# A change to a kernel

A Trainium2 kernel in raw Bass. Each change is traced through the code before it is run; then its result is given, and at the end why.

## The inputs

From the reference program:

~~~python
kernel_name = 'mk_sandwich_d2_jaxref_r8_1a3faf'
~~~

The reference program's inputs, by name, type and shape:

~~~text
L0_attn_x: float32 [1, 2048, 128]
L0_attn_WQ: float32 [128, 128]
L0_attn_WK: float32 [128, 128]
L0_attn_WV: float32 [128, 128]
L0_attn_WO: float32 [128, 128]
L0_ffn_fast_b: float32 [16, 16]
L0_ffn_w_fc: float32 [512, 128]
L0_ffn_w_proj: float32 [128, 512]
L0_ffn_u: float32 [512, 16]
L0_ffn_v: float32 [16, 128]
L0_ffn_gate: float32 []
L1_attn_W_in: float32 [512, 128]
L1_attn_conv_w: float32 [256, 1, 4]
L1_attn_conv_b: float32 [256]
L1_attn_W_x: float32 [96, 256]
L1_attn_W_dt: float32 [256, 64]
L1_attn_b_dt: float32 [256]
L1_attn_A_log: float32 [256, 16]
L1_attn_D_param: float32 [256]
L1_attn_W_out: float32 [128, 256]
L1_ffn_W: float32 [128, 128]
L1_ffn_b: float32 [128]
L1_ffn_lora_down: float32 [4, 100]
L1_ffn_lora_up: float32 [50, 4]
L1_ffn_down_aux: float32 [100, 128]
L1_ffn_up_aux: float32 [128, 50]
~~~

## The kernel

This version passes the check below. Parts that the changes do not touch are left out, as marked.

~~~python
from contextlib import ExitStack
import numpy as np
import concourse.bass as bass
from concourse import mybir
ALU = mybir.AluOpType
ACT = mybir.ActivationFunctionType
AX = mybir.AxisListType
F32 = mybir.dt.float32
BF16 = mybir.dt.bfloat16
I32 = mybir.dt.int32
P = 128
S = 2048
D = 128
HEADS, DK = 16, 8
TILES = S // P
CW = 512
CHUNKS = S // CW
TPC = CW // P
# ... lines 19 to 23 left out
HALVES = DI // P
# ... lines 25 to 29 left out
SPLIT_Q = (0, 0, 1, 1, 0, 2)
SPLIT_K = (0, 1, 0, 1, 2, 0)
ROWS = ROUND * DK
HALF = 64
NORMS = 8
# ... lines 35 to 37 left out
PAIRS = GROUPS // 2
SUBS = 32 // CPG
def build(nc, a):
    ctx = ExitStack()
    with ctx:
        def sb(name, shape, dt=F32):
            return ctx.enter_context(nc.sbuf_tensor(name, shape, dt))
        def sem(name):
            return ctx.enter_context(nc.semaphore(name))
        banks = ctx.enter_context(nc.psum_tensor("bank", [P, 8, CW], F32))
        bank = [banks[:, i, :] for i in range(8)]
# ... lines 49 to 53 left out
        xn = sb("xn", [P, 2, TPC, D])
        xT = sb("xT", [P, 4 + S])
        xTc = [xT[:, 4 + CW * c:4 + CW * (c + 1)] for c in range(CHUNKS)]
        stats = sb("stats", [P, 2 * TILES, 6])
        moments = sb("moments", [P, NORMS * TILES, 2])
        lnvar = sb("lnvar", [P, NORMS * TILES])
        rstd = sb("rstd", [P, NORMS * TILES])
        nrm = sb("nrm", [P, 2, TPC, D])
# ... lines 62 to 79 left out
        sub = xT[:, 4:].rearrange("p (i e) -> p i e", e=D)
        xc = arena_q[:, 0:4096].rearrange("p (h t) -> p h t", h=2)
        sz = arena_q[:, 4096:8192].rearrange("p (h t) -> p h t", h=2)
# ... lines 83 to 85 left out
        NB, NH, NHC = 2, 2, 4
        bu_ring = [ring[:, i:i + 2, :] for i in (0, 2)]
        h_ring = [ring[:, i:i + 2, :] for i in (4, 6)]
        hc_ring = [ring[:, i:i + 2, :] for i in (8, 10, 12, 14)]
# ... lines 90 to 97 left out
        ident = sb("ident", [P, P])
# ... lines 99 to 101 left out
        squares = sb("squares", [P, 3 * TILES])
        ones = sb("ones", [P, P])
# ... lines 104 to 107 left out
        gather = sb("gather", [P, SUBS, 32])
# ... lines 109 to 113 left out
        w_v = sb("w_v", [RANK, D])
# ... lines 115 to 125 left out
        w_l = probs[:, 1, 0, 0:D]
        b_l = sb("b_l", [1, D])
        l_down = sb("l_down", [LR, DDIM])
        l_up = sb("l_up", [UDIM, LR])
        d_aux = probs[0:DDIM, 1, 0, D:2 * D]
        u_aux = probs[:, 1, 0, 2 * D:2 * D + UDIM]
        tern_fc = attn[:, 0, :, :]
        tern_pj = attn[:, 1, :, :].rearrange("p i e -> p (i e)")
        tmp_w = nrm[:, :, :, :].rearrange("p a i e -> p a (i e)")
        scl = sb("scl", [P, 3, HT + 1])
        fcT = sb("fcT", [P, HIDDEN])
        pjT = sb("pjT", [P, HT, D])
        uT = probs[0:RANK, 1, 1, :]
        fbT = probs[0:RANK, 1, 2, 0:RANK]
        q1 = probs[0:RANK, 1, 2, D:2 * D]
# ... lines 141 to 145 left out
        woutT = sb("woutT", [P, HALVES, D])
# ... lines 147 to 151 left out
        uaT = probs[0:UDIM, 1, 2, 2 * D:3 * D]
        r1 = probs[0:LR, 1, 2, 3 * D:4 * D]
        r2 = probs[0:UDIM, 1, 3, 0:D]
        wlT = sb("wlT", [P, D])
# ... lines 156 to 158 left out
        y_a, y_b = probs[:, 0, 0:2, :], probs[:, 0, 2, :]
# ... lines 160 to 164 left out
        eps_col = sb("eps_col", [P, 1])
        h_last, h_next = sb("h_last", [P, 1]), sb("h_next", [P, 1])
        two_ones = float(np.array([0x3F803F80], np.uint32).view(np.float32)[0])
        def q_bank(c, m):
            return bank[(1 if c % 2 == 0 else 4) + m]
        def prep_bank(n):
            return bank[6 + n % 2]
        dxc_ps = banks[:, 0:2, :]
        y_ps = bank[6]
# ... lines 174 to 179 stand in the diff
            c, r = divmod(m, GROUPS)
            hf, r = divmod(r, GROUPS // HALVES)
            return c, hf, r % 4, r // 4
        bc_rows = nc.dram_tensor("bc_rows", (2 * NST, S), F32, kind="Internal").ap()
        scratch = nc.dram_tensor("split_parts", (2, 3, P, S), BF16, kind="Internal").ap()
        x_in = [sem(f"x_in{c}") for c in range(CHUNKS)]
        wqkv_in, weights_in = sem("wqkv_in"), sem("weights_in")
        N_WEIGHTS = 22
        PREP_SLOTS = 11
        consts = sem("consts")
        stats_of = [sem(f"stats{k}") for k in range(8)]
        moments_of = [sem(f"moments{k}") for k in range(8)]
        lnvar_of = [sem(f"lnvar{k}") for k in range(8)]
        rstd_of = [sem(f"rstd{k}") for k in range(8)]
        dve_step = sem("dve_step")
        act_step = sem("act_step")
        xn_done = [sem(f"xn_done{k}") for k in range(4)]
        xT_ps = [sem(f"xT_ps{k}") for k in range(4)]
        xT_done = [sem(f"xT_done{k}") for k in range(4)]
# ... lines 199 to 210 left out
        x1_done, x2_done, x3_done, x4_done = (sem(f"x{i}_done") for i in range(1, 5))
        fc_ps, relu_done, relu2_done, pj_ps = sem("fc_ps"), sem("relu_done"), sem("relu2_done"), sem("pj_ps")
        pre_ps, silu_done = sem("pre_ps"), sem("silu_done")
        dtl_ps, dtl_done, bc_kept = sem("dtl_ps"), sem("dtl_done"), sem("bc_kept")
        bc_in = [sem(f"bc_in{c}") for c in range(CHUNKS)]
        dt_ps, sp_a_done, sp_exp, sp_ln, delta_done, dxc_done = (sem(n) for n in ("dt_ps", "sp_a_done", "sp_exp", "sp_ln", "delta_done", "dxc_done"))
        bt_ps, diag_done, bm_ps, bnd_b_done, bnd_abs, bnd_exp, bnd_done = (sem(n) for n in ("bt_ps", "diag_done", "bm_ps", "bnd_b_done", "bnd_abs", "bnd_exp", "bnd_done"))
        over_done, over_ps, flag_done = sem("over_done"), sem("over_ps"), sem("flag_done")
        delta_ps, dxc_in, decay_done, bu_done, h_done, hc_done, hc_used = (
# ... lines 220 to 226 stand in the diff
        squared = {k: sem(f"squared{k}") for k in (5, 6, 7)}
        nrm_done, x_uncentred = sem("nrm_done"), sem("x_uncentred")
        unit = [(u // QUADS, u % QUADS) for u in range(UNITS)]
        pieces = [[(i, m, g) for g in range(c + 1) for i in range(TPC) for m in range(2)] for c, _ in unit]
        steps = [TPC * (c + 1) for c, _ in unit]
        piece_base = [sum(len(p) for p in pieces[:u]) for u in range(UNITS + 1)]
        step_base = [sum(steps[:u]) for u in range(UNITS + 1)]
        FIRST = 2
# ... lines 235 to 241 left out
        def piece_keys(v, p):
            i, _, g = pieces[v][p]
            return CW if g < unit[v][0] else P * (i + 1)
        def deal_pieces():
# ... lines 246 to 250 left out
            for c, n in zip([c for c, _ in unit], steps):
# ... lines 252 to 254 left out
            at, done = [], 0
            for s in range(STEPS):
                rate = max([(work[n] - work[done]) / (room[t] - room[s]) for t, n in due.items() if t > s] + [0])
                upto = done
                while upto < len(order) and (work[upto + 1] + work[upto]) / 2 - work[done] < rate * (room[s + 1] - room[s]):
                    upto += 1
                upto = max([upto] + [n for t, n in due.items() if t == s + 1])
                at.append(order[done:upto])
                done = upto
# ... lines 264 to 298 left out
        Y_AT, YOUT_AT, SQUARE5, NORM5, ADD5, SQUARE6, NORM6 = 2, 4, 4, 5, 5, 7, 8
        XT3_AT, TAKE3_AT, FIN_AT, SQUARE7, NORM7, ADD7 = 9, 9, 10, 11, 12, 12
        SUM_LAG = 3
        Q = CHUNKS * PAIRS
        block = ctx.enter_context(nc.Block())
        @block.sync
        def _(sp):
            xr = a["L0_attn_x"][0].rearrange("(i p) e -> p i e", p=P)
            for c in range(CHUNKS):
                sp.dma_start(x[:, TPC * c:TPC * (c + 1), :], xr[:, TPC * c:TPC * (c + 1), :]).then_inc(x_in[c], 16)
                if c == 0:
                    for n, w in enumerate(("WQ", "WK", "WV", "WO")):
                        sp.dma_start(w_qkvo[:, n, :], a[f"L0_attn_{w}"]).then_inc(wqkv_in, 16)
            d = lambda dst, src, **k: sp.dma_start(dst, src, **k).then_inc(weights_in, 16)
# ... lines 313 to 322 left out
            d(gate[0:RANK, :], a["L0_ffn_gate"].to_broadcast([RANK, 1]))
# ... lines 324 to 329 left out
            d(b_l[0:1, :], a["L1_ffn_b"].rearrange("(a o) -> a o", a=1))
# ... lines 331 to 334 left out
            def stack_q(c):
                for par in range(2):
                    for t in range(ROUND):
                        src = scratch[0, SPLIT_Q[t]].rearrange("(hp par d) t -> par d hp t", par=2, d=DK)[par]
                        row = HALF * par + DK * t
                        sp.dma_start(qs[row:row + DK, c % 2, :, :], src[:, :, CW * c:CW * (c + 1)]).then_inc(stacked[c], 16)
            def stack_k(c):
                for par in range(2):
                    for t in range(ROUND):
                        src = scratch[1, SPLIT_K[t]].rearrange("(hp par d) t -> par d hp t", par=2, d=DK)[par]
                        row = HALF * par + DK * t
                        sp.dma_start(ks[row:row + DK, :, CW * c:CW * (c + 1)],
                                     src[:, :, CW * c:CW * (c + 1)]).then_inc(stacked[c], 16)
            def store_parts(c):
                for m in range(2):
                    sp.wait_ge(parts_done, 2 * c + m + 1)
                    sp.dma_start(scratch[m, :, :, CW * c:CW * (c + 1)].rearrange("s p t -> p s t"),
                                 parts[:, c % 2, m, :, :]).then_inc(parts_stored[c], 16)
            store_parts(0)
            sp.wait_ge(parts_stored[0], 32)
            sp.wait_ge(pads, 2)
# ... lines 356 to 358 left out
            sp.wait_ge(parts_stored[1], 32)
            stack_q(1)
            stack_k(1)
            for u, (c, quad) in enumerate(unit):
                if u in (4, 6):
                    store_parts(u // 2)
                    sp.wait_ge(parts_stored[u // 2], 32)
                    stack_k(u // 2)
                for c2 in range(2, CHUNKS):
                    if u in next(t for t in turn_at[step_base[QUADS * (c2 - 1)]:] if t)[:1]:
                        sp.wait_ge(sT_ps, 4 * step_base[QUADS * (c2 - 1)])
                        stack_q(c2)
                sp.wait_ge(maxT_done, u + 1)
                for n in range(4):
                    row = HALF * (n % 2) + ROWS
                    sp.dma_start(qs[row:row + 3, c % 2, 2 * quad + n // 2, :],
                                 maxT[3 * n:3 * n + 3, u % 2, :]).then_inc(max_rows[u % 2], 16)
            for c in range(CHUNKS):
                t = slice(CW * c, CW * (c + 1))
                sp.wait_ge(dtl_done, c + 1)
                sp.dma_start(bc_rows[:, t], dtl[DTR:96, c % 2, :]).then_inc(bc_kept, 16)
                sp.wait_ge(bc_kept, 16 * (c + 1))
                for k, dst in enumerate((b_rep, c_rep)):
# ... lines 382 to 391 stand in the diff
                ins.then_inc(consts, 1)
                pool.wait_ge(consts, n)
            chained(nc.gpsimd.memset(ident[:], 1.0), 1)
            chained(nc.gpsimd.affine_select(out=ident[:], in_=ident[:], compare_op=ALU.is_equal, fill=0.0, base=0,
                                            pattern=[[-1, P]], channel_multiplier=1), 2)
            nc.gpsimd.memset(ones[:], 1.0).then_inc(consts, 1)
            nc.gpsimd.memset(xT[:, 0:4], 0.0).then_inc(consts, 1)
            nc.gpsimd.tensor_copy(ident_b[:], ident[:]).then_inc(consts, 1)
            nc.gpsimd.tensor_scalar(centre[:], ident[:], 1.0 / D, None, ALU.subtract).then_inc(consts, 1)
# ... lines 401 to 424 left out
            chained(nc.gpsimd.memset(gather[:], 1.0), 21)
            chained(nc.gpsimd.affine_select(out=gather[:], in_=gather[:], compare_op=ALU.is_ge, fill=0.0, base=0,
                                            pattern=[[P, SUBS], [-NST, 32]], channel_multiplier=1), 22)
            chained(nc.gpsimd.affine_select(out=gather[:], in_=gather[:], compare_op=ALU.is_ge, fill=0.0, base=NST - 1,
                                            pattern=[[-P, SUBS], [NST, 32]], channel_multiplier=-1), 23)
            for u, (c, quad) in enumerate(unit):
                if c and quad == 0:
                    pool.wait_ge(xn_done[0], CHUNKS)
                    for c2 in ((0,), (1,), (2, 3))[c - 1]:
                        for i in range(TPC * c2, TPC * (c2 + 1)):
                            ins = nc.gpsimd.tensor_scalar(x[:, i, :], x[:, i, :], moments[:, i, 0:1], None, ALU.subtract)
                        ins.then_inc(x_centred, 1)
                for j in range(TPC * c, steps[u]):
                    s_ = step_base[u] + j
                    q0 = P * (j - TPC * c)
                    for m in range(2):
                        pool.wait_ge(exp_done, 4 * s_ + 2 * m + 2)
                        now = probs[:, s_ % 3, 2 * m:2 * m + 2, q0:q0 + P]
                        nc.gpsimd.affine_select(out=now, in_=now, compare_op=ALU.is_ge, fill=0.0, base=0,
                                                pattern=[[0, 2], [1, P]], channel_multiplier=-1).then_inc(masked, 1)
            for k in range(ROUNDS):
                if in_round(k, 0):
                    for m in range(HT):
# ... lines 448 to 450 left out
                        nc.gpsimd.tensor_tensor(relu2[:, k % 2, m, :], relu[:, m, :], relu[:, m, :],
                                                ALU.mult).then_inc(relu2_done, 1)
            def clip_input(q):
                b = bu_ring[q % NB]
                pool.wait_ge(bu_done, q + 1)
# ... lines 456 to 458 left out
            for hf in range(HALVES):
                nc.gpsimd.tensor_scalar(d_diag[:, hf, :], ident[:, :], d_par[:, hf:hf + 1], None,
                                        ALU.mult).then_inc(d_ready, 1)
            def gate_y(c, hf):
                now = sz[:, hf, CW * c:CW * (c + 1)]
                n = 2 * c + hf + 1
                pool.wait_ge(y_sum, n)
                nc.gpsimd.tensor_scalar(y_a[:, hf, :], y_a[:, hf, :], 50.0, -50.0, ALU.min, ALU.max).then_inc(y_clip, 1)
                pool.wait_ge(y_clip, n)
                nc.gpsimd.tensor_tensor(now, y_a[:, hf, :], now, ALU.mult).then_inc(y_done, 1)
            def add_normed(c, n, done):
                xs = x[:, TPC * c:TPC * (c + 1), :]
                pool.wait_ge(nrm_done, n)
                nc.gpsimd.tensor_tensor(xs, xs, nrm[:, 0, :, :], ALU.add).then_inc(done, 1)
            def weigh_states(q):
                t = slice(CW * (q // PAIRS), CW * (q // PAIRS + 1))
                pool.wait_ge(h_done, 2 * (q + 1))
                if q >= NHC:
                    pool.wait_ge(hc_used, 2 * (q - NHC + 1))
                c_of_t = c_rep[:, t].rearrange("p (a t) -> p a t", a=1).to_broadcast([P, 2, CW])
                nc.gpsimd.tensor_tensor(hc_ring[q % NHC], h_ring[q % NH], c_of_t, ALU.mult).then_inc(hc_done, 1)
            clip_input(0)
            for q in range(Q):
# ... lines 482 to 484 left out
                if q + 1 < Q:
                    clip_input(q + 1)
                if q + 1 < Q:
                    weigh_states(q)
                if c and i == Y_AT:
                    gate_y(c - 1, 1)
                if i == Y_AT + PAIRS // HALVES:
                    gate_y(c, 0)
                if c and i == ADD5:
# ... lines 494 to 503 stand in the diff
            def transposed_chunk(k, c, src, dst):
                for i in range(TPC):
                    ins = tr(dst[:, P * i:P * (i + 1)], src[:, c % 2, i, :], ident[:, :])
                ins.then_inc(xT_ps[k], 1)
            def qkv(c):
                pe.wait_ge(xn_done[0], c + 1)
                if c:
                    pe.wait_ge(xT_done[0], c)
                transposed_chunk(0, c, xn, bank[0])
                pe.wait_ge(xT_done[0], c + 1)
# ... lines 514 to 519 left out
                mm(q_bank(c, 0), w_qkvo[:, 0, :], xTc[c], start=True, stop=True).then_inc(qkv_ps, 1)
                mm(q_bank(c, 1), w_qkvo[:, 1, :], xTc[c], start=True, stop=True).then_inc(qkv_ps, 1)
                for i in range(TPC):
                    ins = mm(bank[3][:, P * i:P * (i + 1)], xTc[c][:, P * i:P * (i + 1)], w_qkvo[:, 2, :],
                             start=(i == 0), stop=(i == TPC - 1), skip_group_check=True)
# ... lines 525 to 534 left out
            for m in range(HT):
                ins = tr(b0[0:RANK, P * m:P * (m + 1)], w_u[:, m, :], ident[:, :])
            ins.then_inc(prep_pe, 1)
            b1 = slot(1)
            tr(b1[0:RANK, 0:RANK], fb[:, :], ident[0:RANK, 0:RANK])
            tr(b1[0:DDIM, 32:32 + LR], l_down[:, :], ident[0:LR, 0:LR])
            tr(b1[0:LR, 64:64 + UDIM], l_up[:, :], ident[0:UDIM, 0:UDIM])
            tr(b1[:, 2 * P:2 * P + GROUPS], a_rows[:, :], ident[0:GROUPS, 0:GROUPS])
            mm(b1[0:UDIM, P:2 * P], u_aux[:, :], centre[:, :], start=True, stop=True).then_inc(prep_pe, 1)
            b2 = slot(2)
            for i in range(2):
                tr(b2[:, P * i:P * (i + 1)], w_in[:, 2 + i, :], ident[:, :])
            for i in range(2):
                ins = mm(b2[:, 2 * P + P * i:3 * P + P * i], w_out[:, P * i:P * (i + 1)], centre[:, :], start=False,
                         stop=(i == 1), skip_group_check=True)
            ins.then_inc(prep_pe, 1)
            b3 = slot(3)
            for i in range(2):
                tr(b3[:, P * i:P * i + 96], w_x[:, P * i:P * (i + 1)], ident[0:96, 0:96])
            for i in range(2):
                ins = tr(b3[0:DTR, 2 * P + P * i:3 * P + P * i], w_dt[:, i, :], ident[:, :])
# ... lines 556 to 575 left out
            mm(b7[0:LR, P:2 * P], ldT[:, :], d_aux[:, :], start=True, stop=True,
               skip_group_check=True).then_inc(prep_pe, 1)
            b8 = slot(8)
            pe.wait_ge(prep_act, 8)
            mm(b8[0:UDIM, 0:D], luT[:, :], r1[:, :], start=True, stop=True).then_inc(prep_pe, 1)
            b9 = slot(9)
            pe.wait_ge(prep_dve, 3)
            for m in range(HT):
                mm(b9[:, P * m:P * (m + 1)], tern_fc[:, m, :], ident[:, :], start=(m == 0), stop=False,
                   skip_group_check=True)
# ... lines 586 to 591 left out
            mm(b10[:, 0:D], r2[:, :], uaT[:, :], start=False, stop=True).then_inc(prep_pe, 1)
            pe.wait_ge(xT_done[0], CHUNKS)
# ... lines 594 to 641 left out
            def weigh(u, j, part):
# ... lines 643 to 653 left out
                for n in range(4):
                    ins = mm(pv_ps[32 * n:32 * n + 32, lo:hi], vaug[:, j, 4 * quad + n, :],
                             probs[:, s % 3, n, lo:hi], start=(j == 0 and part == 0),
                             stop=(j == steps[u] - 1 and part == 1), tile_position=(0, 32 * n),
                             skip_group_check=True)
# ... lines 659 to 713 left out
            def up_transpose(c):
                pe.wait_ge(xn_done[1], c + 1)
                transposed_chunk(1, c, xn, bank[0])
            def up(c):
                pe.wait_ge(xT_done[1], c + 1)
                for m in range(HT):
                    if HT * c + m >= 2:
                        pe.wait_ge(relu_done, HT * c + m - 1)
                    mm(bank[1 + m % 2], fcT[:, P * m:P * (m + 1)], xTc[c], start=True, stop=True).then_inc(fc_ps, 1)
# ... lines 723 to 731 left out
            def in_projection(c):
                pe.wait_ge(xT_done[2], c + 1)
# ... lines 734 to 741 left out
            def z_projection(c, hf):
                if c and hf == 0:
                    pe.wait_ge(diag_done, c)
                mm(bank[6 + hf], zT[:, P * hf:P * (hf + 1)], xTc[c], start=True, stop=True).then_inc(pre_ps, 1)
            def mamba_transpose(c):
                pe.wait_ge(xn_done[2], c + 1)
# ... lines 748 to 750 left out
            def x_projection(c):
                pe.wait_ge(silu_done, 4 * c + 2)
                pe.wait_ge(xT_done[1], min(c + 4, CHUNKS))
# ... lines 754 to 777 left out
            def spread(dst, src, m):
                c, hf, blk, sub = group_of(m)
                rows = slice(32 * blk, 32 * blk + 32)
                return mm(dst, sel[rows, sub, :], src[rows, hf, CW * c:CW * (c + 1)], start=True, stop=True,
                          tile_position=(32 * blk, 0))
# ... lines 783 to 787 left out
            def spread_dxc(q):
                if q:
                    pe.wait_ge(bu_done, q)
                for i in range(2):
                    spread(dxc_ps[:, i, :], dxc, 2 * q + i).then_inc(dxc_in, 1)
            def spread_both(q):
                if q >= 2:
                    pe.wait_ge(h_done, 2 * (q - 1))
                if q + 1 < Q:
                    pe.wait_ge(bu_done, q + 1)
# ... lines 798 to 800 left out
            def scan_banks_free():
                pe.wait_ge(consts, 23)
                pe.wait_ge(relu_done, HT * CHUNKS)
                pe.wait_ge(xT_done[2], CHUNKS)
# ... lines 805 to 809 left out
            def sum_states(q):
                if q % (PAIRS // HALVES) == 0 and q:
                    pe.wait_ge(y_sum, q // (PAIRS // HALVES))
                if q % (PAIRS // HALVES) == 0:
                    c, hf, _, _ = group_of(2 * q)
                    pe.wait_ge(d_ready, HALVES)
                    mm(y_ps, d_diag[:, hf, :], xc[:, hf, CW * c:CW * (c + 1)], start=True, stop=True)
                pe.wait_ge(hc_done, q + 2)
                for m in range(2 * q, 2 * q + 4):
                    _, _, blk, sub = group_of(m)
                    mm(y_ps[32 * blk:32 * blk + 32, :], gather[:, sub, :], hc_ring[m // 2 % NHC][:, m % 2, :],
                       start=False, stop=(sub == SUBS - 1), tile_position=(0, 32 * blk),
                       skip_group_check=True).then_inc(hc_used, 1)
            def out_projection(c):
                if c:
                    pe.wait_ge(nrm_done, 2 * c)
                for hf in range(HALVES):
                    pe.wait_ge(y_done, 2 * c + hf + 1)
                    for i in range(TPC):
                        t1 = CW * c + P * i
                        ins = mm(tail_ps[:, P * i:P * (i + 1)], sz[:, hf, t1:t1 + P], woutT[:, hf, :],
                                 start=(i == 0 and hf == 0), stop=(hf == HALVES - 1), skip_group_check=True)
                ins.then_inc(yout_ps, 1)
            def last_transpose(c):
                pe.wait_ge(xn_done[3], c + 1)
                transposed_chunk(3, c, xn, tail_ps)
            def last_linear(c):
                pe.wait_ge(xT_done[3], c + 1)
                mm(tail_ps, ones[0:1, :], b_l[:, :].rearrange("p (a e) -> p a e", a=1).to_broadcast([1, TPC, D]),
                   start=True, stop=True)
                for i in range(TPC):
                    ins = mm(tail_ps[:, P * i:P * (i + 1)], xTc[c][:, P * i:P * (i + 1)], wlT[:, :],
                             start=False, stop=True, skip_group_check=True)
                ins.then_inc(fin_ps, 1)
# ... lines 844 to 877 left out
            mm(tail_ps[0:1, 0:1], over[:, :], ones[:, 0:1], start=True, stop=True).then_inc(over_ps, 1)
            pe.wait_ge(flag_done, 1)
            pe.wait_ge(bnd_b_done, 2 * CHUNKS)
            for q in range(Q):
                c, i = divmod(q, PAIRS)
                if q + 1 < Q:
                    spread_both(q + 1)
                if q >= SUM_LAG and q % 2 == 1:
                    sum_states(q - SUM_LAG)
                if c and i == YOUT_AT:
                    out_projection(c - 1)
                if c and i == XT3_AT:
# ... lines 890 to 899 stand in the diff
            def ln_rstd(k, c):
                t = TILES * k + TPC * c
                act.wait_ge(moments_of[k], c + 1)
                f(lnvar[:, t:t + TPC], moments[:, t:t + TPC, 1], ACT.Ln, bias=eps_col[:, 0:1]).then_inc(lnvar_of[k], 1)
                act.wait_ge(lnvar_of[k], c + 1)
                f(rstd[:, t:t + TPC], lnvar[:, t:t + TPC], ACT.Exp, scale=-0.5).then_inc(rstd_of[k], 1)
            def take_xT(k, c, src):
                act.wait_ge(xT_ps[k], c + 1)
                f(xTc[c], src, ACT.Copy).then_inc(xT_done[k], 1)
            def square_tiles(k, c, tile_of):
                for i in range(TPC):
                    n = TILES * (k - 5) + TPC * c + i
                    ins = f(nrm[:, 1, i, :], tile_of(i), ACT.Square, accum_out=squares[:, n:n + 1])
                ins.then_inc(squared[k], 1)
            def tail_tile(i):
                return tail_ps[:, P * i:P * (i + 1)]
            def square_rstd(k, c):
                t = TILES * k + TPC * c
                n = TILES * (k - 5) + TPC * c
                act.wait_ge(squared[k], c + 1)
                f(lnvar[:, t:t + TPC], squares[:, n:n + TPC], ACT.Ln, bias=eps_col[:, 0:1],
                  scale=1.0 / D).then_inc(lnvar_of[k], 1)
                act.wait_ge(lnvar_of[k], c + 1)
                f(rstd[:, t:t + TPC], lnvar[:, t:t + TPC], ACT.Exp, scale=-0.5).then_inc(rstd_of[k], 1)
                act.wait_ge(rstd_of[k], c + 1)
            def finish_on_act(c, i):
                if i == SQUARE5:
                    act.wait_ge(yout_ps, c + 1)
# ... lines 928 to 935 stand in the diff
                        r = TILES * 5 + TPC * c + t
                        ins = f(nrm[:, 0, t, :], tail_tile(t), ACT.Copy, scale=rstd[:, r:r + 1])
                    ins.then_inc(nrm_done, 1)
                if i == SQUARE6:
                    act.wait_ge(x3_done, c + 1)
                    square_tiles(6, c, lambda t: x[:, TPC * c + t, :])
                if i == NORM6:
                    square_rstd(6, c)
                    if c >= 2:
                        act.wait_ge(xT_ps[3], c - 1)
                    for t in range(TPC):
                        r = TILES * 6 + TPC * c + t
                        ins = f(xn[:, c % 2, t, :], x[:, TPC * c + t, :], ACT.Copy, scale=rstd[:, r:r + 1])
                    ins.then_inc(xn_done[3], 1)
                if i == TAKE3_AT:
                    take_xT(3, c, tail_ps)
                if i == SQUARE7:
                    act.wait_ge(fin_ps, c + 1)
# ... lines 954 to 961 stand in the diff
                        ins = f(nrm[:, 0, t, :], tail_tile(t), ACT.Identity, scale=rstd[:, r:r + 1],
                                bias=moments[:, TPC * c + t, 0:1])
                    ins.then_inc(nrm_done, 1)
            nc.scalar.preload_act_table_set("natural_log_exp_and_others")
            act.wait_ge(eps_set, 1)
            for c in range(CHUNKS):
                ln_rstd(0, c)
            def take_qkv(c):
                take_xT(0, c, bank[0])
# ... lines 971 to 977 left out
                f(vaug[:, TPC * c:TPC * (c + 1), :, 0:DK],
                  bank[3].rearrange("p (i h d) -> p i h d", i=TPC, h=HEADS), ACT.Copy).then_inc(v_taken, 1)
# ... lines 980 to 989 left out
            f(neg_a[:, :, :], a_log[:, :, :], ACT.Exp).then_inc(act_step, 1)
# ... lines 991 to 995 left out
            f(neg_ag[:, :], b1[:, 2 * P:2 * P + GROUPS], ACT.Exp)
# ... lines 997 to 1002 left out
            took(f(woutT[:, :, :].rearrange("p h e -> p (h e)"), b2[:, 2 * P:4 * P], ACT.Copy))
# ... lines 1004 to 1017 left out
            f(q1[:, :], prep_bank(7)[0:RANK, 0:D], ACT.Copy, scale=gate[0:RANK, 0:1])
            took(f(r1[:, :], prep_bank(7)[0:LR, P:2 * P], ACT.Copy))
            act.wait_ge(prep_pe, 9)
            took(f(r2[:, :], prep_bank(8)[0:UDIM, 0:D], ACT.Copy))
# ... lines 1022 to 1049 left out
            for u, (c, _) in enumerate(unit):
                for j in range(steps[u]):
                    s_ = step_base[u] + j
                    q0 = max(0, P * (j - TPC * c))
                    for n in range(4):
# ... lines 1055 to 1057 left out
                        f(probs[:, s_ % 3, n, q0:CW], st_bank[(4 * s_ + n) % 3][:, q0:CW],
                          ACT.Exp, scale=DK ** -0.5).then_inc(exp_done, 1)
# ... lines 1060 to 1069 left out
            for k in range(ROUNDS):
                if in_round(k, 0):
# ... lines 1072 to 1075 left out
                    for m in range(HT):
# ... lines 1077 to 1079 left out
                        f(relu[:, m, :], bank[1 + m % 2], ACT.Relu).then_inc(relu_done, 1)
# ... lines 1081 to 1091 left out
                if in_round(k, 3):
                    c = k - 3
                    for hf in range(HALVES):
# ... lines 1095 to 1098 left out
                        f(bnd_a[:, hf, :], delta[:, hf, CW * c:CW * (c + 1)], ACT.Exp,
                          scale=a_max[:, hf:hf + 1]).then_inc(bnd_exp, 1)
# ... lines 1101 to 1106 left out
                if in_round(k, 2):
                    c = k - 2
                    t = slice(CW * c, CW * (c + 1))
                    nc.scalar.preload_act_table_set("silu_and_others")
                    for hf in range(HALVES):
                        act.wait_ge(pre_ps, 4 * c + hf + 1)
                        f(xc[:, hf, t], bank[4 + hf], ACT.Silu, bias=conv_b[:, hf:hf + 1]).then_inc(silu_done, 1)
                    act.wait_ge(pre_ps, 4 * c + 3)
                    f(sz[:, 0, t], bank[6], ACT.Silu).then_inc(silu_done, 1)
# ... lines 1116 to 1120 left out
                    f(dtl[:, c % 2, :], bank[0][0:96, :], ACT.Copy).then_inc(dtl_done, 1)
                    act.wait_ge(pre_ps, 4 * c + 4)
                    f(sz[:, 1, t], bank[7], ACT.Silu).then_inc(silu_done, 1)
                    nc.scalar.preload_act_table_set("natural_log_exp_and_others")
                    for hf in range(HALVES):
                        act.wait_ge(sp_a_done, 2 * c + hf + 1)
                        f(sp_b[:, hf, :], sp_a[:, hf, :], ACT.Exp).then_inc(sp_exp, 1)
                    for hf in range(HALVES):
                        act.wait_ge(sp_exp, 2 * c + hf + 1)
                        f(sp_a[:, hf, :], sp_b[:, hf, :], ACT.Ln, bias=1.0).then_inc(sp_ln, 1)
            def decay(q):
                for m in (2 * q, 2 * q + 1):
                    c, hf, blk, sub = group_of(m)
                    g = GROUPS // HALVES * hf + SUBS * blk + sub
                    act.wait_ge(delta_ps, m + 1)
                    f(decay_bank(m), decay_bank(m), ACT.Exp, scale=neg_ag[:, g:g + 1]).then_inc(decay_done, 1)
            def keep_last(q):
# ... lines 1138 to 1141 left out
                f(carry[:, r:r + 2], h_ring[q % NH][:, :, CW - 1], ACT.Copy).then_inc(carry_done, 1)
            def take_y(c, hf):
                act.wait_ge(hc_used, GROUPS * c + GROUPS // HALVES * (hf + 1))
                if c:
                    act.wait_ge(y_done, 2 * c + hf - 1)
                f(y_a[:, hf, :], y_ps, ACT.Copy).then_inc(y_sum, 1)
            decay(0)
            for q in range(Q):
                c, i = divmod(q, PAIRS)
                if q + 1 < Q:
                    decay(q + 1)
                if c and i == Y_AT:
                    take_y(c - 1, 1)
                if i == Y_AT + PAIRS // HALVES:
                    take_y(c, 0)
                if c:
# ... lines 1158 to 1165 stand in the diff
            step = [0]
            def chained(ins):
                ins.then_inc(dve_step, 1)
                step[0] += 1
                dve.wait_ge(dve_step, step[0])
            def ln_stats(k, c, tile_of):
                t = TILES * k + TPC * c
                for i in range(TPC):
                    ins = v.bn_stats(stats[:, t % (2 * TILES) + i, :], tile_of(i))
                ins.then_inc(stats_of[k], 1)
                dve.wait_ge(stats_of[k], c + 1)
                for i in range(TPC):
                    ins = v.bn_aggr(moments[:, t + i, :], stats[:, t % (2 * TILES) + i, :])
                ins.then_inc(moments_of[k], 1)
            def normalised(k, c, tile_of, out):
                t = TILES * k + TPC * c
                dve.wait_ge(rstd_of[k], c + 1)
                for i in range(TPC):
                    ins = v.tensor_scalar(out[:, c % 2, i, :], tile_of(i), moments[:, t + i, 0:1],
                                          rstd[:, t + i:t + i + 1], ALU.subtract, ALU.mult)
# ... lines 1186 to 1192 left out
            def pre_norm(k, j, c):
                if c >= 2:
                    dve.wait_ge(xT_ps[j], c - 1)
                normalised(k, c, x_tile(c), attn if j == 2 else xn).then_inc(xn_done[j], 1)
            def post_norm(k, c, tile_of, done):
                t = TILES * k + TPC * c
                dve.wait_ge(rstd_of[k], c + 1)
                for i in range(TPC):
                    xs = x[:, TPC * c + i, :]
                    ins = v.scalar_tensor_tensor(xs, tile_of(i), rstd[:, t + i:t + i + 1], xs, ALU.mult, ALU.add)
                ins.then_inc(done, 1)
                dve.wait_ge(done, c + 1)
            v.memset(eps_col[:, :], EPS).then_inc(eps_set, 1)
# ... lines 1206 to 1263 left out
            def piece_max(w_, p):
                c, _ = unit[w_]
# ... lines 1266 to 1283 left out
            def take_heads(u):
# ... lines 1285 to 1290 left out
                v.tensor_tensor(attn[:, c % 2, :, 32 * quad:32 * quad + 32].rearrange("p i (n d) -> p i n d", n=4),
                                o[:, :, :, 0:DK],
                                rsum[:, u % 2, :, :].rearrange("p i (n a) -> p i n a", a=1).to_broadcast([P, TPC, 4, DK]),
                                ALU.mult).then_inc(attn_done, 1)
# ... lines 1295 to 1306 left out
            def centre_rows():
                v.bn_stats(w_stats[:, 0, :], w_qkvo[:, 3, :])
                v.bn_stats(w_stats[0:1, 1, :], b_l[:, :]).then_inc(w_stat, 1)
# ... lines 1310 to 1314 left out
                v.tensor_scalar(b_l[:, :], b_l[:, :], w_mean[0:1, 1, 0:1], None, ALU.subtract).then_inc(w_centred, 1)
# ... lines 1316 to 1334 left out
            def scan_input(q):
# ... lines 1336 to 1342 left out
                v.tensor_tensor(bu_ring[q % NB], dxc_ps, b_of_t, ALU.mult).then_inc(bu_done, 1)
# ... lines 1344 to 1357 left out
            def take_delta(c):
# ... lines 1359 to 1362 left out
                for hf in range(HALVES):
                    t = slice(CW * c, CW * (c + 1))
                    dve.wait_ge(delta_done, 2 * c + hf + 1)
                    v.tensor_tensor(dxc[:, hf, t], delta[:, hf, t], xc[:, hf, t], ALU.mult).then_inc(dxc_done, 1)
            def bound_input(c):
                dve.wait_ge(bm_ps, c + 1)
                for hf in range(HALVES):
                    dve.wait_ge(dxc_done, 2 * c + hf + 1)
                    v.tensor_tensor(bnd_b[:, hf, :], dxc[:, hf, CW * c:CW * (c + 1)], bmax_bank(c),
                                    ALU.mult).then_inc(bnd_b_done, 1)
            def bound_scan(c):
                dve.wait_ge(bnd_abs, 2 * c + HALVES)
                chained(v.tensor_scalar(bnd_h[:, :, :], bnd_h[:, :, :], 10.0, None, ALU.min))
                for hf in range(HALVES):
                    dve.wait_ge(bnd_exp, 2 * c + hf + 1)
                    ins = v.tensor_tensor_scan(bnd_b[:, hf, :], bnd_a[:, hf, :], bnd_h[:, hf, :],
                                               bnd_c[:, hf:hf + 1] if c else 0.0, ALU.mult, ALU.add)
# ... lines 1380 to 1383 left out
            for k in range(ROUNDS):
# ... lines 1385 to 1392 left out
                if in_round(k, 1):
                    dve.wait_ge(pj_ps, k)
                    ln_stats(3, k - 1, ps_tile(bank[3]))
                    post_norm(3, k - 1, ps_tile(bank[3]), x2_done)
# ... lines 1397 to 1412 left out
            v.tensor_copy(over_i[:, :], tail_ps[0:1, 0:1]).then_inc(flag_done, 1)
            dve.wait_ge(flag_done, 1)
            sure = dve.value_load(over_i[0:1, 0:1])
            def ready_for_scan(m):
                q = m // 2
                dve.wait_ge(clip_done, q + 1)
                dve.wait_ge(decay_done, m + 1)
                if q >= NH:
                    dve.wait_ge(hc_done, q - NH + 1)
# ... lines 1422 to 1447 stand in the diff
                    if 2 <= q + 1 < Q:
                        scan_input(q + 1)
                    for m in (2 * q, 2 * q + 1):
# ... lines 1451 to 1463 stand in the diff
            def clipped_scan(m):
                h, dec, bu = h_ring[m // 2 % NH][:, m % 2, :], decay_bank(m), bu_ring[m // 2 % NB][:, m % 2, :]
                dve.drain()
                v.tensor_copy(h_last[:, :], start_of(m))
                dve.drain()
                with dve.Fori(0, CW) as i:
                    v.scalar_tensor_tensor(h_next[:, :], dec[:, bass.ds(i, 1)], h_last[:, 0:1], bu[:, bass.ds(i, 1)],
                                           ALU.mult, ALU.add)
                    dve.drain()
# ... lines 1473 to 1487 left out
def kernel(**inputs):
# ... lines 1489 to 1497 left out
    aps["out"] = nc.dram_tensor("out_x", (1, S, D), F32, kind="ExternalOutput").ap()
    build(nc, aps)
    return run(nc, [arrays], core_ids=[0]).results[0]["out_x"]
~~~

## The check

Each version is built for the chip and then run in the instruction-level simulator with its race detector on. The run must end, and the outputs must be finite and agree with the reference within bounds. A version can fail by a data race, a semaphore race, a deadlock, NaN or inf, wrong values, a read of memory that it has not written, or a refusal by the build. The simulator fills memory that was never written with NaN and refuses most reads of bytes that still belong to an earlier tile. The race detector takes semaphore waits and drains, with what follows from them, as order. Queue order serves between TensorE's matmuls and transposes, except in the row-tile case below; on another engine it does not order a compute instruction's write after an earlier compute instruction's read, whatever the distance. It also counts as data races, when nothing orders them, two engines on one PSUM bank and 32-partition quadrant, reads included; two matmuls from different row tiles of one tiling mode into one bank and quadrant; and two Pool instructions in which different Q7 cores both read or both write the same 16 partitions, the cores being counted from each operand's start partition. A wait on an engine's compute instruction covers its earlier compute instructions. Most reads of SBUF or PSUM bytes last written under another tensor's name are refused, padding included.

## Change 1, to the kernel above

~~~diff
--- before.py
+++ after.py
@@ -174,6 +174,11 @@
         tail_ps = bank[7]
         def bmax_bank(c):
             return bank[1] if c < CHUNKS - 1 else bank[6]
+        LAST, PART = CHUNKS - 1, TPC // 2
+        def part_tiles(g):
+            return [(i, TPC * LAST + i) for i in range(PART * g, PART * (g + 1))]
+        def part_bank(k, g):
+            return bank[2 * k + g]
         def decay_bank(m):
             return bank[2 + m % 4]
         def group_of(m):
@@ -220,7 +225,7 @@
             sem(n) for n in ("delta_ps", "dxc_in", "decay_done", "bu_done", "h_done", "hc_done", "hc_used"))
         y_done, yout_ps, fin_ps, stored = (sem(n) for n in ("y_done", "yout_ps", "fin_ps", "stored"))
         clip_done, carry_set, carry_done, y_sum, y_clip = (sem(n) for n in ("clip_done", "carry_set", "carry_done", "y_sum", "y_clip"))
-        d_ready = sem("d_ready")
+        d_ready, last_weighed = sem("d_ready"), sem("last_weighed")
         eps_set = sem("eps_set")
         masked = sem("masked")
         w_stat, w_centred, x_centred = sem("w_stat"), sem("w_centred"), sem("x_centred")
@@ -382,10 +387,14 @@
                     rows = bc_rows[NST * k:NST * (k + 1), t].rearrange("(a n) t -> a n t", a=1)
                     sp.dma_start(dst[:, t], rows.to_broadcast([CPG, NST, CW])).then_inc(bc_in[c], 16)
             outr = a["out"][0].rearrange("(i p) e -> p i e", p=P)
-            for c in range(CHUNKS):
+            for c in range(LAST):
                 sp.wait_ge(x4_done, c + 1)
                 sp.dma_start(outr[:, TPC * c:TPC * (c + 1), :], x[:, TPC * c:TPC * (c + 1), :]).then_inc(stored, 16)
-            sp.wait_ge(stored, 16 * CHUNKS)
+            for g in range(2):
+                t = TPC * LAST + PART * g
+                sp.wait_ge(x4_done, LAST + g + 1)
+                sp.dma_start(outr[:, t:t + PART, :], x[:, t:t + PART, :]).then_inc(stored, 16)
+            sp.wait_ge(stored, 16 * (LAST + 2))
         @block.gpsimd
         def _(pool):
             def chained(ins, n):
@@ -494,10 +503,11 @@
                     add_normed(c - 1, 2 * (c - 1) + 1, x3_done)
                 if c and i == ADD7:
                     add_normed(c - 1, 2 * (c - 1) + 2, x4_done)
-            pool.wait_ge(xn_done[3], CHUNKS)
-            for i in range(S // P - TPC, S // P):
-                ins = nc.gpsimd.tensor_scalar(x[:, i, :], x[:, i, :], moments[:, i, 0:1], None, ALU.add)
-            ins.then_inc(x_uncentred, 1)
+            for g in range(2):
+                pool.wait_ge(xn_done[3], LAST + g + 1)
+                for _, n in part_tiles(g):
+                    ins = nc.gpsimd.tensor_scalar(x[:, n, :], x[:, n, :], moments[:, n, 0:1], None, ALU.add)
+                ins.then_inc(x_uncentred, 1)
         @block.tensor
         def _(pe):
             mm, tr = pe.matmul, pe.transpose
@@ -890,10 +900,42 @@
                     last_transpose(c - 1)
                 if c and i == FIN_AT:
                     last_linear(c - 1)
-            sum_states(Q - 2)
-            out_projection(CHUNKS - 1)
-            last_transpose(CHUNKS - 1)
-            last_linear(CHUNKS - 1)
+            def last_sums(q):
+                if q < Q - 1:
+                    pe.wait_ge(hc_done, Q - 1)
+                else:
+                    pe.wait_ge(last_weighed, 1)
+                for m in range(2 * q, 2 * q + 2):
+                    _, _, blk, sub = group_of(m)
+                    mm(y_ps[32 * blk:32 * blk + 32, :], gather[:, sub, :], hc_ring[m // 2 % NHC][:, m % 2, :],
+                       start=False, stop=True, tile_position=(0, 32 * blk),
+                       skip_group_check=True).then_inc(hc_used, 1)
+            def last_projection(hf, tiles):
+                for i, n in tiles:
+                    ins = mm(part_bank(0, i // PART)[:, P * i:P * (i + 1)], sz[:, hf, P * n:P * (n + 1)], woutT[:, hf, :],
+                             start=(i % PART == 0 and hf == 0), stop=(hf == HALVES - 1), skip_group_check=True)
+                return ins
+            last_sums(Q - 2)
+            last_sums(Q - 1)
+            pe.wait_ge(y_done, 2 * LAST + 1)
+            last_projection(0, part_tiles(0) + part_tiles(1))
+            for g in range(2):
+                mm(part_bank(2, g)[:, CW // 2 * g:CW // 2 * (g + 1)], ones[0:1, :],
+                   b_l[:, :].rearrange("p (a e) -> p a e", a=1).to_broadcast([1, PART, D]), start=True, stop=True)
+            for g in range(2):
+                pe.wait_ge(y_done, 2 * LAST + g + 2)
+                last_projection(1, part_tiles(g)).then_inc(yout_ps, 1)
+            for g in range(2):
+                pe.wait_ge(xn_done[3], LAST + g + 1)
+                for i, _ in part_tiles(g):
+                    ins = tr(part_bank(1, g)[:, P * i:P * (i + 1)], xn[:, LAST % 2, i, :], ident[:, :])
+                ins.then_inc(xT_ps[3], 1)
+            for g in range(2):
+                pe.wait_ge(xT_done[3], LAST + g + 1)
+                for i, _ in part_tiles(g):
+                    ins = mm(part_bank(2, g)[:, P * i:P * (i + 1)], xTc[LAST][:, P * i:P * (i + 1)], wlT[:, :],
+                             start=False, stop=True, skip_group_check=True)
+                ins.then_inc(fin_ps, 1)
         @block.scalar
         def _(act):
             f = nc.scalar.activation
@@ -928,8 +970,6 @@
                     square_tiles(5, c, tail_tile)
                 if i == NORM5:
                     square_rstd(5, c)
-                    if c == CHUNKS - 1:
-                        return
                     if c:
                         act.wait_ge(x4_done, c)
                     for t in range(TPC):
@@ -954,8 +994,6 @@
                     square_tiles(7, c, tail_tile)
                 if i == NORM7:
                     square_rstd(7, c)
-                    if c == CHUNKS - 1:
-                        return
                     act.wait_ge(x3_done, c + 1)
                     for t in range(TPC):
                         r = TILES * 7 + TPC * c + t
@@ -1158,8 +1196,27 @@
                     finish_on_act(c - 1, i)
                 if c < CHUNKS - 1:
                     keep_last(q)
-            for i in range(SQUARE5, NORM7 + 1):
-                finish_on_act(CHUNKS - 1, i)
+            def last_rstd(k, g, tile_of):
+                for i, n in part_tiles(g):
+                    s = TILES * (k - 5) + n
+                    ins = f(nrm[:, 1, i, :], tile_of(i, n), ACT.Square, accum_out=squares[:, s:s + 1])
+                ins.then_inc(squared[k], 1)
+                n = part_tiles(g)[0][1]
+                s, t = TILES * (k - 5) + n, TILES * k + n
+                act.wait_ge(squared[k], LAST + g + 1)
+                f(lnvar[:, t:t + PART], squares[:, s:s + PART], ACT.Ln, bias=eps_col[:, 0:1],
+                  scale=1.0 / D).then_inc(lnvar_of[k], 1)
+                act.wait_ge(lnvar_of[k], LAST + g + 1)
+                f(rstd[:, t:t + PART], lnvar[:, t:t + PART], ACT.Exp, scale=-0.5).then_inc(rstd_of[k], 1)
+            for g in range(2):
+                act.wait_ge(yout_ps, LAST + g + 1)
+                last_rstd(5, g, lambda i, n: part_bank(0, g)[:, P * i:P * (i + 1)])
+            for g in range(2):
+                act.wait_ge(x3_done, LAST + g + 1)
+                last_rstd(6, g, lambda i, n: x[:, n, :])
+            for g in range(2):
+                act.wait_ge(fin_ps, LAST + g + 1)
+                last_rstd(7, g, lambda i, n: part_bank(2, g)[:, P * i:P * (i + 1)])
         @block.vector
         def _(dve):
             v = nc.vector
@@ -1422,26 +1479,45 @@
                     dve.wait_ge(carry_done, min(q - NH + 1, Q - PAIRS))
             def start_of(m):
                 return carry[:, m % GROUPS:m % GROUPS + 1]
-            def last_clip():
+            def last_gate():
                 dve.wait_ge(hc_used, GROUPS * CHUNKS)
-                v.tensor_scalar(y_b, y_ps, 50.0, -50.0, ALU.min, ALU.max).then_inc(y_clip, 1)
-            def last_gate():
-                now = sz[:, 1, CW * (CHUNKS - 1):]
-                dve.wait_ge(y_clip, 2 * CHUNKS)
-                v.tensor_tensor(now, y_b, now, ALU.mult).then_inc(y_done, 1)
+                for g in range(2):
+                    t = slice(CW // 2 * g, CW // 2 * (g + 1))
+                    now = sz[:, 1, CW * LAST + t.start:CW * LAST + t.stop]
+                    v.tensor_scalar(y_b[:, t], y_ps[:, t], 50.0, -50.0, ALU.min, ALU.max).then_inc(y_clip, 1)
+                    dve.wait_ge(y_clip, 2 * LAST + 1 + g + 1)
+                    v.tensor_tensor(now, y_b[:, t], now, ALU.mult).then_inc(y_done, 1)
             def last_weigh():
                 q = Q - 1
                 dve.wait_ge(h_done, 2 * Q)
                 dve.wait_ge(hc_used, 2 * (q - NHC + 1))
                 c_of_t = c_rep[:, S - CW:].rearrange("p (a t) -> p a t", a=1).to_broadcast([P, 2, CW])
-                v.tensor_tensor(hc_ring[q % NHC], h_ring[q % NH], c_of_t, ALU.mult).then_inc(hc_done, 1)
-            def last_add(k, done):
-                for i in range(TPC):
-                    n = TILES * k + S // P - TPC + i
-                    xs = x[:, S // P - TPC + i, :]
-                    ins = v.scalar_tensor_tensor(xs, tail_ps[:, P * i:P * (i + 1)], rstd[:, n:n + 1], xs,
+                v.tensor_tensor(hc_ring[q % NHC], h_ring[q % NH], c_of_t, ALU.mult).then_inc(last_weighed, 1)
+            def last_add(k, g, src, done):
+                for i, n in part_tiles(g):
+                    r = TILES * k + n
+                    ins = v.scalar_tensor_tensor(x[:, n, :], src[:, P * i:P * (i + 1)], rstd[:, r:r + 1], x[:, n, :],
                                                  ALU.mult, ALU.add)
                 ins.then_inc(done, 1)
+            def last_chunk():
+                last_gate()
+                for g in range(2):
+                    dve.wait_ge(rstd_of[5], LAST + g + 1)
+                    last_add(5, g, part_bank(0, g), x3_done)
+                for g in range(2):
+                    dve.wait_ge(rstd_of[6], LAST + g + 1)
+                    for i, n in part_tiles(g):
+                        r = TILES * 6 + n
+                        ins = v.tensor_scalar(xn[:, LAST % 2, i, :], x[:, n, :], rstd[:, r:r + 1], None, ALU.mult)
+                    ins.then_inc(xn_done[3], 1)
+                for g in range(2):
+                    t = slice(CW // 2 * g, CW // 2 * (g + 1))
+                    dve.wait_ge(xT_ps[3], LAST + g + 1)
+                    v.tensor_copy(xTc[LAST][:, t], part_bank(1, g)[:, t]).then_inc(xT_done[3], 1)
+                for g in range(2):
+                    dve.wait_ge(rstd_of[7], LAST + g + 1)
+                    dve.wait_ge(x_uncentred, g + 1)
+                    last_add(7, g, part_bank(2, g), x4_done)
             def steps_of_scan(scan):
                 for q in range(Q):
                     c, i = divmod(q, PAIRS)
@@ -1451,13 +1527,7 @@
                         ready_for_scan(m)
                         scan(m)
                 last_weigh()
-                last_clip()
-                last_gate()
-                dve.wait_ge(rstd_of[5], CHUNKS)
-                last_add(5, x3_done)
-                dve.wait_ge(rstd_of[7], CHUNKS)
-                dve.wait_ge(x_uncentred, 1)
-                last_add(7, x4_done)
+                last_chunk()
             def plain_scan(m):
                 v.tensor_tensor_scan(h_ring[m // 2 % NH][:, m % 2, :], decay_bank(m), bu_ring[m // 2 % NB][:, m % 2, :],
                                      start_of(m), ALU.mult, ALU.add).then_inc(h_done, 1)
~~~

### Trace

1. Hunks in order.
   - Setup: LAST=3, PART=2. `part_tiles(0)`=[(0,12),(1,13)], `part_tiles(1)`=[(2,14),(3,15)]. `part_bank(k,g)` is bank 2k+g: projection 0/1, transpose 2/3, linear 4/5.
   - One new semaphore, `last_weighed`.
   - SP: chunks 0..2 are stored whole, chunk 3 in two halves; the final wait is 16*5.
   - Pool: the un-centring is done per half, `x_uncentred` 1 and 2.
   - PE: new `last_sums`, `last_projection`, bias, transposes and linear.
   - ACT: early returns removed; `last_rstd` per half for k=5,6,7.
   - DVE: halved `last_gate`, `last_weigh` on the new semaphore, `last_add` per half, `last_chunk` replacing the tail calls.

2. Sums. Does the split cover the pairs once? In the loop the last `sum_states` is at q=Q-1 with argument Q-4; it takes m from 2Q-8 to 2Q-5, pairs Q-4 and Q-3. `last_sums(Q-2)` and `last_sums(Q-1)` each take two m. `hc_used` therefore ends at 2Q = GROUPS*CHUNKS, which `last_gate` awaits. The four last groups are the last `sub` of blocks 0..3, so `stop=True` equals the old condition.

3. `hc_done`. Pool runs `weigh_states(q)` only for q+1<Q, so it reaches Q-1, and `last_sums(Q-2)` waits Q-1. The DVE product for Q-1 now increments `last_weighed`, awaited by `last_sums(Q-1)`. `ready_for_scan` needs at most Q-2 (NH=2). No printed wait wants Q. `last_weigh` still waits `hc_used` 2(Q-4), met by `sum_states(Q-6)` at q=Q-3, so its ring slot is free.

4. Are banks 0..5 free when PE writes them? Banks 0/1 were `dxc_ps`, read by DVE in `scan_input`; banks 2..5 were decay banks, written by PE and ACT and read by DVE scans. PE passes `pe.wait_ge(last_weighed, 1)` first. That DVE instruction follows all `scan_input` calls and `dve.wait_ge(h_done, 2 * Q)`, and the scans waited on `decay_done`. All three engines are therefore finished there. The same chain matters for row tiles: `spread` wrote these banks from row tiles 32*blk, and the K=1 bias comes from another. Queue order alone would not serve, but the chain spread, ACT/DVE, `last_weighed`, PE is semaphore order.

5. Projection flags. hf=0: i=0 starts bank 0 at columns 0:128; i=1 has no start, but its bits were just cleared over the whole 2 KiB bank, so it overwrites, as the Trainium skill's PSUM page describes for groups sharing a bank. i=2 starts bank 1 at 256:384 and i=3 overwrites at 384:512. hf=1 then adds. The bias writes 0:256 of bank 4 and 256:512 of bank 5; linear tiles P*i fall in precisely those columns with the bits set, and add.

6. `y_done` has two producers. Pool gives up to 7 (chunk 3, hf 0), DVE gives 8 and 9. Could DVE arrive before Pool's 7? Pool issues `gate_y(3,0)` before `weigh_states(Q-2)`: with DI=256 as HALVES=2 implies, its index is Y_AT+PAIRS//HALVES, inside the loop. `hc_done` Q-1 covers it, PE waits for that, and DVE waits for PE's last `hc_used`. So 7 precedes 8. `y_clip` goes the same way: Pool 7, then DVE 8 and 9, awaited as 2*3+1+g+1 = 8, 9. PE waits 7, then 8, then 9; the halves of `sz` at tokens 1536:1792 and 1792:2048 are tiles 12,13 and 14,15, matching.

7. Other counts for chunk 3, starting from 3 after chunks 0..2: `yout_ps`, `xT_ps[3]`, `fin_ps`, `squared`, `lnvar_of`, `rstd_of` 5..7, `x3_done`, `xn_done[3]`, `xT_done[3]`, `x4_done` all go 4, 5, and every wait is LAST+g+1. Where the producer changes:
   - `x3_done`: ACT waited 3 in `finish_on_act(2, SQUARE6)` before `rstd_of[5]` 4, so Pool's 3 precedes DVE's 4.
   - `xn_done[3]`: ACT's three precede its later `rstd_of[6]`, awaited by DVE.
   - `xT_done[3]`: PE waited 3 in `last_linear(2)` before giving `xT_ps[3]` 4.
   - `x4_done`: DVE waits `x_uncentred`, issued on Pool after `add_normed(2,...)`.

8. Removed waits. Old `out_projection(3)` waited `nrm_done` 6 to free bank 7; the new tail does not touch bank 7. Old NORM6 at c=3 waited `xT_ps[3]` 2 before overwriting `xn[:, 1]`. Is that slot still protected with DVE writing it? DVE waits `rstd_of[6]` 4; ACT before that ran `take_xT(3, 2)`, which waited `xT_ps[3]` 3, so the chunk 1 transposes are complete.

9. PSUM conflicts between halves. PE finishes bank 0, then writes bank 1 while ACT squares bank 0. DVE reads bank 0 after `rstd_of[5]` 4 while ACT may be in bank 1; for each half, ACT's reads end before its rstd. `last_gate` reads bank 6, which PE no longer writes. Transposes use bank 2, then 3; DVE copies bank 2 at 0:256 after 4 and bank 3 at 256:512 after 5. Linear: bank 4 is read by ACT, then DVE, while PE or ACT is in bank 5. No bank is shared at any point without a wait.

10. SBUF hazards. `x` tiles: DVE add, `x3_done`, ACT square, `rstd_of[6]`, DVE `xn`, `xn_done[3]`, Pool add, `x_uncentred`, DVE add, `x4_done`, SP. Each edge has its own semaphore per half. `xTc[3]` overwritten by DVE: earlier PE reads precede `xT_ps[3]` 4. ACT's scratch `nrm[:, 1, i]` is rewritten for k=6 after ACT waited `squared[5]`; the Ln reads `squares` after that wait and the Exp reads `lnvar` after `lnvar_of`. Could ACT's accumulator columns collide? TILES*(k-5)+n with n 12..15 is unique per k. Within `last_gate`, `y_b` is read only after its `y_clip` wait.

11. Deadlock. Along the chain: DVE gate 8, 9; PE yout 4, 5; ACT rstd5; DVE add; ACT rstd6; DVE xn; PE transposes; DVE copies; PE linear; ACT rstd7; DVE final adds; Pool needs only `xn_done[3]`. Each engine's program order follows that chain; no backward edge appears. The plain and clipped branches both call `last_chunk`, so the counts agree either way.

12. Operands. `scalar_tensor_tensor` has one PSUM and one SBUF tensor, the copy is PSUM to SBUF in fp32, Pool touches only SBUF, and the Square input may be PSUM. Each matmul stays in one bank. The semaphore total cannot be formed from the printed lines; growth is one.

13. Weighing. No fault was found. The riskiest access is PE's reuse of the scan banks 0..5; `pe.wait_ge(last_weighed, 1)` closes it, with `xT_ps[3]` 3 closing the moved `xn` write. The forecast is that the version passes, with the left-out lines the remaining doubt.

Verdict before the run: it passes the check (chance of passing: 87 in 100).

### Result

The version passed the check. It also gave the right result on a Trainium2 chip.

## Why change 1 passed

A near version failed with a data race:

~~~text
PsumBankConflict: PSUM bank conflict (core 0): Activation READ(bank) and the earlier PE WRITE(bank) both use PSUM bank 7, partitions 0-31, and nothing orders them: the earlier instruction is PE instruction #3967 and engine Activation is only synchronized with PE instructions through #3965.
Prior Instruction I-6761 :  PE Matmult out=[dt.float32@bank_set+3968:[[4096, 128], [1, 128]]] in=[dt.float32@woutT_set+128:[[256, 128], [1, 128]], dt.float32@arena_q_set+8064:[[8192, 128], [1, 128]]] start_tensor_calc=False stop_tensor_calc=True tile_size=(128, 128) tile_position=(0, 0)  update:S[yout_ps]++1
[cut]
~~~

From that version to this one (the hunks that bear on the fault; 3 others are left out):

~~~diff
--- before.py
+++ after.py
@@ -178,4 +178,6 @@
         def part_tiles(g):
             return [(i, TPC * LAST + i) for i in range(PART * g, PART * (g + 1))]
+        def part_bank(k, g):
+            return bank[2 * k + g]
         def decay_bank(m):
             return bank[2 + m % 4]
@@ -911,15 +913,14 @@
             def last_projection(hf, tiles):
                 for i, n in tiles:
-                    ins = mm(tail_ps[:, P * i:P * (i + 1)], sz[:, hf, P * n:P * (n + 1)], woutT[:, hf, :],
-                             start=(i == 0 and hf == 0), stop=(hf == HALVES - 1), skip_group_check=True)
+                    ins = mm(part_bank(0, i // PART)[:, P * i:P * (i + 1)], sz[:, hf, P * n:P * (n + 1)], woutT[:, hf, :],
+                             start=(i % PART == 0 and hf == 0), stop=(hf == HALVES - 1), skip_group_check=True)
                 return ins
             last_sums(Q - 2)
             last_sums(Q - 1)
-            pe.wait_ge(nrm_done, 2 * LAST)
             pe.wait_ge(y_done, 2 * LAST + 1)
             last_projection(0, part_tiles(0) + part_tiles(1))
-            pe.wait_ge(bu_done, Q)
-            mm(bank[1], ones[0:1, :], b_l[:, :].rearrange("p (a e) -> p a e", a=1).to_broadcast([1, TPC, D]),
-               start=True, stop=True)
+            for g in range(2):
+                mm(part_bank(2, g)[:, CW // 2 * g:CW // 2 * (g + 1)], ones[0:1, :],
+                   b_l[:, :].rearrange("p (a e) -> p a e", a=1).to_broadcast([1, PART, D]), start=True, stop=True)
             for g in range(2):
                 pe.wait_ge(y_done, 2 * LAST + g + 2)
@@ -1210,5 +1211,5 @@
             for g in range(2):
                 act.wait_ge(yout_ps, LAST + g + 1)
-                last_rstd(5, g, lambda i, n: tail_ps[:, P * i:P * (i + 1)])
+                last_rstd(5, g, lambda i, n: part_bank(0, g)[:, P * i:P * (i + 1)])
             for g in range(2):
                 act.wait_ge(x3_done, LAST + g + 1)
@@ -1503,5 +1504,5 @@
                 for g in range(2):
                     dve.wait_ge(rstd_of[5], LAST + g + 1)
-                    last_add(5, g, tail_ps, x3_done)
+                    last_add(5, g, part_bank(0, g), x3_done)
                 for g in range(2):
                     dve.wait_ge(rstd_of[6], LAST + g + 1)
~~~

The tail now works in halves, so one engine reads the first half while PE still produces the second. The place most easily broken is the output projection: ACT starts after `act.wait_ge(yout_ps, LAST + g + 1)`, which at g=0 is 4, while PE goes on with tiles 14 and 15.

The near version put both halves in `tail_ps`, bank 7. The message's PE #3967 writes bank offset 3968 = 7*512+384, tile 3 of the chunk. Its `sz` operand at 8064 is half 1, token 1920, and it carries the second `yout_ps` increment of the tail. ACT was synchronised only through #3965, likely the first half's last matmul; the ACT read is likely the first half's Square. The columns are disjoint, but the check's rule counts two engines on one bank and 32-partition quadrant. The Trainium skill's PSUM page agrees: a TensorE write against a ScalarE read collides on the chip even at disjoint columns.

Here `part_bank(0, i // PART)` sends the halves to banks 0 and 1, and `last_rstd` and `last_add` read the same bank. These were scan banks; `pe.wait_ge(last_weighed, 1)` comes after every DVE scan. That also covers the dropped `bu_done` wait, and leaving bank 7 makes the `nrm_done` wait needless.

The trace in hindsight. The forecast was right. Step 9 decided it: "DVE reads bank 0 after `rstd_of[5]` 4 while ACT may be in bank 1", with PE finishing bank 0 before its `hf=1` matmuls write bank 1 (the `hf=0` ones wrote both banks earlier). That is the separation the near version lacked. Step 13 ranked the reuse of the scan banks as riskier; step 4 closes that with `last_weighed`, but the near run failed on the shared half bank instead. Step 6 rested on the left-out `DI` and `GROUPS` for its placing of `gate_y(3,0)`. The pass settles the left-out-lines doubt of step 13 for the simulator, and the separate chip run gave the right result.

To carry over. When a stage is split so that one engine reads a finished part while TensorE writes the next, check that the two parts lie in different PSUM banks or quadrants, not only in different columns, and that each reused bank's old users are waited for.
